# A change to a kernel

A Trainium2 kernel in raw Bass. Each change is traced through the code before it is run; then its result is given, and at the end why.

## The inputs

From the reference program:

~~~python
kernel_name = 'mk_xattn_ffn_d2_seqx_r8_3f48c3'
~~~

The reference program's inputs, by name, type and shape:

~~~text
x: float32 [16, 64, 512]
ctx_4096: float32 [16, 64, 512]
L0_ffn_U1: float32 [512, 128]
L0_ffn_V1: float32 [128, 2752]
L0_ffn_U2: float32 [1376, 128]
L0_ffn_V2: float32 [128, 512]
L0_ffn_b1: float32 [2752]
L0_ffn_b2: float32 [512]
L1_xattn_Wq: float32 [1536, 512]
L1_xattn_Wk: float32 [384, 512]
L1_xattn_Wv: float32 [384, 512]
L1_xattn_Wo: float32 [512, 1536]
L1_ffn_gate_w: float32 [16, 512]
L1_ffn_bias: float32 [16]
L1_ffn_Wg: float32 [16, 256, 512]
L1_ffn_Wu: float32 [16, 256, 512]
L1_ffn_Wd: float32 [16, 512, 256]
L1_ffn_Sg: float32 [256, 512]
L1_ffn_Su: float32 [256, 512]
L1_ffn_Sd: float32 [512, 256]
~~~

## The kernel

This version passes the check below. Parts that the changes do not touch are left out, as marked.

~~~python
from contextlib import ExitStack
import concourse.bass as bass
from concourse import mybir
F32 = mybir.dt.float32
I32 = mybir.dt.int32
U32 = mybir.dt.uint32
ALU = mybir.AluOpType
ACT = mybir.ActivationFunctionType
AX_X = mybir.AxisListType.X
P = 128
B, S, D = 16, 64, 512
T = B * S
J = T // P
KC = D // P
DH = 8
RANK, INTER = 128, 1376
NF = -(-INTER // P)
LASTF = INTER - (NF - 1) * P
G, HG, HD = 4, 4, 96
NQT = G * 3
E, I, TOPK = 16, 256, 4
EW = (KC + I // P) * D
COLS = (48, 48, 48, 48, E, E)
COL0 = (0, 48, 96, 144, 192, 208)
TW = 224
TILES = T * TOPK // P + E - 1
RING = 4
EARLY = 4
EPS = 1e-5
SCALE = float(HD) ** -0.5
def build(nc, x_d, ctx_d, ctxT_d, cst_d, u1_d, v1_d, u2_d, v2_d, b1_d, b2_d,
          wq_d, wk_d, wv_d, wo_d, gw_d, gb_d, we_d, ws_d, free_d, out_d):
    slot_d = nc.dram_tensor("slot_rows", ((P + 1) * P, D), F32, kind="Internal").ap()
    blocks_d = slot_d.rearrange("(c p) d -> c p d", p=P)
    id_d = nc.dram_tensor("slots", (P, 2 * P), F32, kind="Internal").ap()
    with ExitStack() as stack:
        def sb(name, shape, dt=F32):
            return stack.enter_context(nc.sbuf_tensor(name, shape, dt))
        def sem(name):
            return stack.enter_context(nc.semaphore(name))
# ... lines 41 to 48 left out
        zrow = sb("zrow", [P, 2, D])
        ident, blk8, tri, ones = (cst[:, i * P:(i + 1) * P] for i in range(4))
        c0 = 4 * P
        iota16 = cst[:, c0:c0 + 16]
# ... lines 53 to 135 left out
        ringi = sb("ringi", [P, E], I32)
        idrow = sb("idrow", [P, P, 2])
        ids = sb("ids", [P, P + 1], I32)
        wts = sb("wts", [P, P + 1])
        sidx = sb("sidx", [P, 2], I32)
        blank = rq[:, 7168:8192]
        ps = stack.enter_context(nc.psum_tensor("ps", [P, 8, 512], F32))
# ... lines 143 to 206 left out
        s_tab = sem("tables_done")
        s_idl = sem("slot_tokens_loaded")
        s_idt = sem("slot_tokens_transposed")
        s_ids = sem("slot_tokens_ready")
        s_hg = sem("shared_gate_up_done")
        s_hraw = sem("shared_gate_up_kept")
# ... lines 213 to 225 left out
        s_esil = sem("expert_silu_done")
        s_ez = sem("expert_act_done")
        s_tz = sem("act_transposed")
        s_tzc = sem("act_copied")
# ... lines 230 to 243 left out
        def unit():
            return ("kv", fill.pop(0))
# ... lines 246 to 267 left out
        for h in range(2):
            beside = {0: [(1, 6), (1, 7)], 1: [(2, j) for j in range(4)]}[h]
            for c in range(NF):
                prog.append(("f_gu", h, c))
                if h == 1 and c < 2:
                    prog += [("f_out", j) for j in ((1, 2), (3,))[c]]
                if c:
                    prog.append(("f_z", h, c - 1))
                i = c // 2
                if c % 2 == 0 and i < len(beside):
                    if beside[i] != (1, 6):
                        prog.append(("ln_stat", *beside[i]))
                if c % 2 == 1 and i < len(beside):
                    prog.append(("ln_z", *beside[i]))
                if c % 2 == 0 and 1 <= i <= len(beside):
                    prog.append(("ln_t", *beside[i - 1]))
            prog += [("f_z", h, NF - 1), ("f_oz", h)]
# ... lines 285 to 300 left out
        NU = 2 * B
        tail_of = ((10, 1, "ln_z"), (11, 2, "ln_t"), (12, 1, "gate"), (13, 1, "place"))
        WAY = [((7, 0, "op0"), (9, 0, "op1"), (9, 1, "ln_stat")) + tail_of,
# ... lines 304 to 306 left out
        def way(n, place):
            here = [(what, 3, j) if what[:3] == "ln_" else (what, j)
                    for j in range(J) for off, at, what in WAY[(j >= 4) + (j >= 5)] if at == place and n == 4 * j + off]
            prog.extend(sorted(here, key=lambda step: step[0] != "ln_z"))
        BESIDE = {25: (0,), 28: (1,), 29: (2,)}
        since = len(prog)
        for n in range(NU + 1):
# ... lines 314 to 321 left out
            q, r = n // 8, n % 8
            if q < 3 and r % 2 == 0:
                prog.append(("q", q + 1, r // 2))
            way(n, 0)
# ... lines 326 to 338 left out
        def order(kinds):
            return {step: i for i, step in enumerate(p for p in prog if p[0] in kinds)}
        TRN = order(("a_t", "ln_t", "t", "gate", "place", "count"))
        KVN = order(("kv",))
        LNN = order(("ln_z",))
        STN = order(("a_stat", "ln_stat"))
        block = stack.enter_context(nc.Block())
        def halves(unit):
            return slice(S * unit[-1], S * unit[-1] + S)
        def shared_down(j):
            return ps[:, (6 if j < J - 2 else 4) + j % 2, :]
# ... lines 350 to 422 left out
        def _(pool):
            def link(ins, n=[0]):
                n[0] += 1
                ins.then_inc(chain_p, 1)
                pool.wait_ge(chain_p, n[0])
# ... lines 428 to 433 left out
            def root(col):
                stats[0] += 1
                pool.wait_ge(s_stat, stats[0])
                link(pool.tensor_scalar(ve[:, col:col + 1], mv[:, col, 1:2], EPS, None, ALU.add))
                pool.tensor_tensor(rstd[:, col:col + 1], ve[:, col:col + 1], half[:, :], ALU.pow).then_inc(s_rstd, 1)
            def place_ids(j):
                for k in range(TOPK):
                    if j:
                        pool.wait_ge(s_sc[k], 16 * j)
                    pool.indirect_dma_start(
                        out=id_d.rearrange("a (b c) -> (a b) c", c=2),
                        out_offset=bass.IndirectOffsetOnAxis(ap=sloti[:, j, k:k + 1], axis=0),
                        in_=tokw[:, j, k, :], in_offset=None).then_inc(s_sc[k], 16)
            for step in prog:
# ... lines 448 to 453 left out
                elif step[0] == "ln_stat":
                    root(J * step[1] + step[2])
                    if step[1] == 3 and step[2] >= J - 2:
                        place_ids(step[2] - 2)
                elif step[0] == "ln_z" and step[1] == 1:
                    j = step[2]
                    if j == 0:
# ... lines 461 to 480 left out
            for k in range(TOPK):
                pool.wait_ge(s_sc[k], 16 * J)
            pool.dma_start(idrow[:, :, :].rearrange("p a c -> p (a c)"), id_d).then_inc(s_idl, 16)
            pool.wait_ge(s_tabl, 1)
            pool.wait_ge(s_tab, 1)
            pool.wait_ge(s_ids, 1)
            pool.wait_ge(s_free, 1)
            pool.wait_ge(s_pad, 16)
            pool.wait_ge(s_out, 16 * J)
            def add_rows(i, par, before):
                col = pool.value_load(tab[0:1, bass.ds(i, 1)], min_val=0, max_val=P)
                if not isinstance(i, int) or i >= 2:
                    pool.wait_ge(s_ys[par], i * 8 if par == 0 else i * 8 - 8)
                pool.tensor_copy(sidx[:, par:par + 1], ids[:, bass.ds(col, 1)]).then_inc(s_si, 1)
                if before is not None:
                    pool.wait_ge(s_ys[1 - par], before)
# ... lines 497 to 502 left out
            def rows_before(i):
                return pool.value_load(tab[0:1, bass.ds(i + COL0[3], 1)], min_val=16, max_val=8 * TILES + 16)
# ... lines 505 to 515 left out
        def _(act):
# ... lines 517 to 523 left out
            def copied(step, dst):
                n = TRN[step]
                act.wait_ge(s_tr, n + 1)
                act.copy(dst, ps[:, n % 2, :] if len(dst.shape) == 2 else
                         ps[:, n % 2, :].rearrange("p (k t) -> p k t", k=KC)).then_inc(s_trc, 1)
            def out_rows(j):
                act.wait_ge(s_x4, j + 1)
                act.dma_start(out_d[j * P:(j + 1) * P, :], xr[:, j, :]).then_inc(s_out, 16)
            for step in prog:
# ... lines 533 to 556 left out
                elif kind == "kv":
# ... lines 558 to 561 left out
                    if unit[0] == "k":
                        _, t, h, _ = unit
                        bs = slice(8 * h, 8 * h + 8)
                        act.copy(kT[0:HD, t, bs, halves(unit)],
                                 bank[0:HD, :].rearrange("p (b s) -> p b s", b=8))
                        act.copy(kT[32 * t:32 * t + 32, 3, bs, halves(unit)],
                                 bank[HD:P, :].rearrange("p (b s) -> p b s", b=8)).then_inc(s_prc, 1)
                    else:
                        j = unit[1]
                        act.copy(v[halves(unit), 2 * j, :], bank[0:S, 0:G * HD])
                        act.copy(v[halves(unit), 2 * j + 1, :], bank[S:P, 0:G * HD]).then_inc(s_prc, 1)
                elif kind == "f_in":
                    h = step[1]
                    act.wait_ge(s_pt, h + 1)
                    act.copy(pT, ps[:, 7, :]).then_inc(s_ptc, 1)
                elif kind == "f_gu":
                    _, h, c = step
# ... lines 579 to 587 left out
                elif kind == "f_oz":
                    act.wait_ge(s_oz, step[1] + 1)
                    act.copy(oz, ps[:, 6, :]).then_inc(s_ozc, 1)
                elif kind == "q":
                    _, q, g = step
                    if q == 1 and g == 0:
                        act.wait_ge(s_fill, 5 * 16)
                    act.wait_ge(s_q, 4 * q + g + 1)
                    act.copy(qT[0:HD, q % 2, :, 4 * g:4 * g + 3, :].rearrange("p b h s -> p h b s"),
                             ps[0:HD, 4:6, :].rearrange("p a b -> p (a b)")[:, 0:768]
                             .rearrange("p (h b s) -> p h b s", h=3, b=4)).then_inc(s_qca, 1)
# ... lines 599 to 603 left out
                    for u in range(4):
                        e = act.activation(prob[:, n % 2, u, :], ps[:, 2 + n % 2, u * P:(u + 1) * P], ACT.Exp,
                                           bias=snm[:, n % 4, u:u + 1], scale=SCALE,
                                           accum_out=ssum[:, n % 4, u:u + 1])
                    e.then_inc(s_p, 1)
                elif kind == "t":
                    n = step[1]
                    if n >= 2:
                        act.wait_ge(s_o, n - 1)
                    copied(step, probT[:, n % 2, :])
                elif kind == "gate":
                    j = step[1]
                    n = TRN[step]
                    act.wait_ge(s_tr, n + 1)
                    if j:
                        act.wait_ge(s_mk, j)
                    act.activation(gsc[:, 0, :], ps[:, n % 2, 0:E], ACT.Exp, scale=-1.0).then_inc(s_trc, 1)
                elif kind in ("place", "count"):
                    n = TRN[step]
                    act.wait_ge(s_tr, n + 1)
                    if kind == "count":
                        act.copy(nE, ps[:, n % 2, 0:E]).then_inc(s_trc, 1)
                    else:
                        if step[1]:
                            act.wait_ge(s_sl, step[1])
                        act.copy(pos[:, :], ps[:, n % 2, 0:E]).then_inc(s_trc, 1)
                elif kind == "sh_gu":
                    j = step[1]
                    act.wait_ge(s_hg, j + 1)
                    if j < EARLY:
                        act.copy(graw[:, j, :], ps[:, 4 + j % 2, :]).then_inc(s_hraw, 1)
                    else:
                        act.wait_ge(s_hz, j - 1)
                        act.activation(sg[:, j % 2, :], ps[:, 4 + j % 2, 0:I], ACT.Silu).then_inc(s_hsil, 1)
                elif kind == "sh_silu":
                    j = step[1]
                    act.wait_ge(s_hraw, j + 1)
                    if j >= 2:
                        act.wait_ge(s_hz, j - 1)
                    act.activation(sg[:, j % 2, :], graw[:, j, 0:I], ACT.Silu).then_inc(s_hsil, 1)
                elif kind == "sh_t":
                    j = step[1]
                    act.wait_ge(s_ht, j + 1)
                    act.copy(zgT[:, j % 2, :], ps[:, 2 + j % 2, 0:I]).then_inc(s_htc, 1)
                elif kind == "tables":
                    act.wait_ge(s_tabt, 1)
                    act.copy(tab[:, :], ps[0:1, 1, 0:TW]).then_inc(s_tab, 1)
                elif kind == "sh_d" and step[1] >= 3:
                    out_rows(step[1] - 3)
            def x_copy(i, par):
                act.wait_ge(s_tx, i + 1)
                act.copy(xT[:, par, :], ps[:, par, :]).then_inc(s_txc, 1)
            def z_copy(i, par):
                act.wait_ge(s_tz, i + 1)
                act.copy(zgT[:, par, :], ps[:, 2 + par, 0:I]).then_inc(s_tzc, 1)
            def silu(i, par):
                act.wait_ge(s_eg, i + 1)
                act.activation(sg[:, par, :], ps[:, 4 + par, 0:I], ACT.Silu).then_inc(s_esil, 1)
            def x_load(i, par):
                block_of = act.value_load(tab[0:1, bass.ds(i, 1)], min_val=0, max_val=P)
                act.wait_ge(s_tx, i - 1)
                act.dma_start(xrow[:, par, :], blocks_d[bass.ds(block_of, 1), :, :].rearrange("a p d -> (a p) d"))\
                    .then_inc(s_gx[par], 16)
            x_copy(0, 0)
            act.wait_ge(s_tabl, 1)
            act.wait_ge(s_tab, 1)
            tail = act.value_load(head[0:1, 4:5], min_val=28, max_val=TILES - 3)
            def act_step(i, par, more=True):
                x_copy(i + 1, 1 - par)
                if not isinstance(i, int) or i:
                    z_copy(i - 1, 1 - par)
                if more:
                    x_load(i + 3, 1 - par)
                silu(i, par)
            x_load(2, 0)
            act_step(0, 0)
            act.wait_ge(s_idt, 1)
            act.copy(ids[:, 0:P], ps[:, 7, 0:P])
            act.copy(wts[:, 0:P], ps[:, 7, P:2 * P]).then_inc(s_ids, 1)
            for i in range(1, 4):
                act_step(i, i % 2)
            with act.Fori(4, tail, 2) as n:
                act_step(n, 0)
                act_step(n + 1, 1)
            act_step(tail, 0)
            act_step(tail + 1, 1, more=False)
            act_step(tail + 2, 0, more=False)
            z_copy(tail + 2, 0)
            silu(tail + 3, 1)
            z_copy(tail + 3, 1)
        @block.vector
        def _(dve):
            count = [0]
            def link(ins):
                count[0] += 1
                ins.then_inc(chain_v, 1)
                dve.wait_ge(chain_v, count[0])
            def probs(n):
                dve.wait_ge(s_p, n + 1)
                link(dve.reciprocal(srs[:, n % 4, :], ssum[:, n % 4, :]))
                dve.tensor_tensor(prob[:, n % 2, :, :], prob[:, n % 2, :, :],
                                  srs[:, n % 4, :].rearrange("p (u a) -> p u a", a=1).to_broadcast((P, 4, P)),
                                  ALU.mult).then_inc(s_pn, 1)
            def pick(row, j, to):
                link(dve.tensor_tensor(ohs[:, :, :], onehot[:, j, :, :],
                                       row.rearrange("p (a e) -> p a e", a=1).to_broadcast((P, TOPK, E)), ALU.mult))
                link(dve.tensor_reduce(to, ohs[:, :, :], AX_X, ALU.add))
            nt, used, endT, startT, ordi, ordx, skip, one, tmp = (tb[:, i, :] for i in range(1, 10))
            hit = tt[:, 0:E]
            ue = tt[:, E:2 * E]
            eu = tt[:, 2 * E:3 * E]
            def chosen(to, row, op, key, values):
                link(dve.scalar_tensor_tensor(hit, row, key, values, op, ALU.mult))
                return dve.tensor_reduce(to, hit, AX_X, ALU.add)
            def route_loads():
                dve.wait_ge(s_trc, TRN[("count",)] + 1)
                g8 = tt[:, 0:E * 8].rearrange("p (e m) -> p e m", m=8)
                link(dve.tensor_tensor(g8, nE.rearrange("p (e a) -> p e a", a=1).to_broadcast((P, E, 8)),
                                       m128.rearrange("p (a m) -> p a m", a=1).to_broadcast((P, E, 8)), ALU.is_gt))
                link(dve.tensor_reduce(nt, g8, AX_X, ALU.add))
                link(dve.tensor_scalar(used, nt, 0.0, None, ALU.is_gt))
                link(dve.tensor_tensor_scan(ordi, one, used, 0.0, ALU.mult, ALU.add))
                link(dve.tensor_tensor(ordx, ordi, used, ALU.subtract))
                link(dve.tensor_tensor(ue, used, iota16, ALU.mult))
                link(chosen(tf[:, 0:1], ordx, ALU.is_equal, 0.0, ue))
                link(chosen(tf[:, 1:2], ordx, ALU.is_equal, 1.0, ue))
                link(dve.tensor_copy(tf[:, 2:3], ordi[:, E - 1:E]))
                link(dve.tensor_tensor_scan(endT, one, nt, 0.0, ALU.mult, ALU.add))
                half_tiles = tt[:, 3 * E:3 * E + 24]
                link(dve.tensor_scalar(half_tiles, odd24, endT[:, E - 1:E], None, ALU.is_le))
                link(dve.tensor_reduce(tf[:, 5:6], half_tiles, AX_X, ALU.add))
                link(dve.tensor_scalar(tf[:, 3:4], tf[:, 5:6], 2.0, -5.0, ALU.mult, ALU.add))
                link(dve.tensor_scalar(tf[:, 4:5], tf[:, 5:6], 2.0, -4.0, ALU.mult, ALU.add))
                dve.tensor_copy(head[:, 0:5], tf[:, 0:5]).then_inc(s_tabl, 1)
            def route_columns():
                behind = tf[:, 6:7]
                order = tf[:, 7:8]
                link(dve.tensor_scalar(skip[:, 1:E], nt[:, 0:E - 1], -1.0, float(T // P), ALU.mult, ALU.add))
                link(dve.tensor_tensor(startT, endT, nt, ALU.subtract))
                link(dve.tensor_tensor(eu, endT, used, ALU.mult))
                link(dve.tensor_scalar(behind, part, endT[:, E - 1:E], None, ALU.is_ge))
                link(chosen(cols[:, 0:1], startT, ALU.is_le, part, skip))
                link(dve.tensor_scalar(cols[:, 0:1], cols[:, 0:1], part, float(P), ALU.add, ALU.min))
                link(dve.scalar_tensor_tensor(cols[:, 0:1], behind, float(P), cols[:, 0:1], ALU.mult, ALU.max))
                link(chosen(cols[:, 1:2], startT, ALU.is_le, part, used))
                link(dve.tensor_scalar(order, cols[:, 1:2], -1.0, None, ALU.add))
                link(chosen(cols[:, 2:3], iota16, ALU.is_equal, order, ringo))
                link(chosen(cols[:, 3:4], startT, ALU.is_equal, part, used))
                link(dve.tensor_tensor(cols[:, 3:4], cols[:, 3:4], behind, ALU.max))
                link(dve.tensor_scalar(cols[:, 3:4], cols[:, 3:4], 16.0, landed, ALU.mult, ALU.add))
                link(chosen(cols[:, 4:5], ordx, ALU.is_equal, part, ue))
                chosen(cols[:, 5:6], ordx, ALU.is_equal, part4, eu).then_inc(s_tabc, 1)
            def stat(col, src):
                link(dve.bn_stats(st[:, col % 2, :], src))
                dve.bn_aggr(mv[:, col, :], st[:, col % 2, :]).then_inc(s_stat, 1)
            for step in prog:
# ... lines 760 to 826 left out
                elif kind == "q":
                    _, q, g = step
                    if q == 1 and g == 0:
                        dve.wait_ge(s_fill, 5 * 16)
                    dve.wait_ge(s_q, 4 * q + g + 1)
# ... lines 832 to 846 left out
                elif kind == "pv":
# ... lines 848 to 851 left out
                    dve.wait_ge(s_o, n + 1)
                    if j >= 2 and b % 2 == 0 and hf == 0:
                        dve.wait_ge(s_op, j - 1)
                    src = ps[:, 6, :].rearrange("p (g h q) -> p g h q", g=2, h=HG)
                    dst = oT[:, j % 2, 6 * hf:6 * hf + 6, side].rearrange("p (g t) q -> p g t q", g=2)
                    for g in range(2):
                        dve.tensor_copy(dst[0:HD, g, :, :], src[0:HD, g, 0:3, :])
                    for t in range(3):
                        c = dve.tensor_copy(dst[HD:P, :, t, :], src[32 * t:32 * t + 32, :, 3, :])
                    c.then_inc(s_oc, 1)
                elif kind == "op1":
                    j = step[1]
                    dve.wait_ge(s_op, j + 1)
                    dve.tensor_tensor(xr[:, j, :], ps[:, 7, :], xr[:, j, :], ALU.add).then_inc(s_x3, 1)
                elif kind == "gate_v":
                    j = step[1]
                    if j == 0:
                        dve.wait_ge(s_small, 32)
                        dve.wait_ge(s_tables, 16)
                        dve.wait_ge(s_ms, 3)
                        link(dve.tensor_copy(tokw[:, :, :, 0],
                                             tokid[:, 0:J].rearrange("p (j a) -> p j a", a=1).to_broadcast((P, J, TOPK))))
                        link(dve.tensor_copy(ids[:, P:P + 1], tokid[:, J:J + 1]))
                        link(dve.tensor_copy(ringi[:, :], ringo))
                        link(dve.memset(one, 1.0))
                        link(dve.memset(skip[:, 0:1], 0.0))
                        dve.memset(wts[:, P:P + 1], 0.0).then_inc(s_free, 1)
                    dve.wait_ge(s_trc, TRN[("gate", j)] + 1)
                    link(dve.tensor_scalar(gsc[:, 1, :], gsc[:, 0, :], 1.0, None, ALU.add))
                    link(dve.reciprocal(gsc[:, 2, :], gsc[:, 1, :]))
                    link(dve.tensor_tensor(gsc[:, 3, :], gsc[:, 2, :], gb[:, :], ALU.add))
                    link(dve.max(top8[:, :], gsc[:, 3, :]))
                    link(dve.max_index(idx8[:, :], top8[:, :], gsc[:, 3, :]))
                    link(dve.tensor_copy(idxf[:, :], idx8[:, :]))
                    link(dve.tensor_tensor(onehot[:, j, :, :],
                                           idxf[:, 0:TOPK].rearrange("p (k a) -> p k a", a=1).to_broadcast((P, TOPK, E)),
                                           iota16.rearrange("p (a e) -> p a e", a=1).to_broadcast((P, TOPK, E)),
                                           ALU.is_equal))
                    link(dve.tensor_reduce(mask[:, j, :], onehot[:, j, :, :].rearrange("p k e -> p e k"), AX_X, ALU.add))
                    dve.tensor_tensor(mcum[:, j + 1, :], mcum[:, j, :], mask[:, j, :], ALU.add).then_inc(s_mk, 1)
                    link(dve.tensor_reduce(wsum[:, :], top8[:, 0:TOPK], AX_X, ALU.add))
                    link(dve.tensor_scalar(wsum[:, :], wsum[:, :], 1e-20, None, ALU.add))
                    link(dve.reciprocal(wsum[:, :], wsum[:, :]))
                    link(dve.tensor_scalar(tokw[:, j, :, 1], top8[:, 0:TOPK], wsum[:, 0:1], None, ALU.mult))
                elif kind == "place":
                    j = step[1]
                    dve.wait_ge(s_trc, TRN[step] + 1)
                    dve.wait_ge(s_mk, j + 1)
                    link(dve.tensor_tensor(slot[:, :], pos[:, :], iota16c, ALU.add))
                    pick(slot[:, :], j, slotf[:, :])
                    dve.tensor_copy(sloti[:, j, :], slotf[:, :]).then_inc(s_sl, 1)
                elif kind == "route":
                    (route_loads, route_columns)[step[1]]()
                elif kind == "sh_silu":
                    j = step[1]
                    dve.wait_ge(s_hsil, j + 1)
                    dve.tensor_tensor(zs[:, j, :], graw[:, j, I:2 * I], sg[:, j % 2, :], ALU.mult).then_inc(s_hz, 1)
                elif kind == "sh_gu" and step[1] >= EARLY:
                    j = step[1]
                    dve.wait_ge(s_hsil, j + 1)
                    dve.tensor_tensor(zs[:, j, :], ps[:, 4 + j % 2, I:2 * I], sg[:, j % 2, :],
                                      ALU.mult).then_inc(s_hz, 1)
                elif kind == "sh_d":
                    j = step[1]
                    dve.wait_ge(s_hd, j + 1)
                    dve.wait_ge(s_x3, j + 1)
                    dve.tensor_tensor(xr[:, j, :], shared_down(j), xr[:, j, :], ALU.add).then_inc(s_x4, 1)
            def mul(i, par):
                dve.wait_ge(s_esil, i + 1)
                dve.tensor_tensor(zg[:, par, :], ps[:, 4 + par, I:2 * I], sg[:, par, :], ALU.mult).then_inc(s_ez, 1)
            def column(i):
                return dve.value_load(tab[0:1, bass.ds(i, 1)], min_val=0, max_val=P)
            def y_copy(i, par):
                col = column(i)
                dve.wait_ge(s_ed, i + 2)
                if not isinstance(i, int) or i >= 2:
                    dve.wait_ge(s_ys[par], i * 8 if par == 0 else i * 8 - 8)
                dve.tensor_scalar(yrow[:, par, :], ps[:, 6 + par, :], wts[:, bass.ds(col, 1)], None,
                                  ALU.mult).then_inc(s_yc, 1)
            dve.wait_ge(s_tabl, 1)
            tail = dve.value_load(head[0:1, 4:5], min_val=28, max_val=TILES - 3)
            for i in range(4):
                if i == 2:
                    dve.wait_ge(s_ids, 1)
                if i >= 2:
                    y_copy(i - 2, i % 2)
                mul(i, i % 2)
            with dve.Fori(4, tail + 4, 2) as n:
                for i, par in ((n, 0), (n + 1, 1)):
                    y_copy(i - 2, par)
                    mul(i, par)
            for i in (0, 1):
                y_copy(tail + 2 + i, i)
        @block.tensor
        def _(pe):
            pe.wait_ge(s_cst, 16)
            def tbank(step):
                n = TRN[step]
                if n >= 2:
                    pe.wait_ge(s_trc, n - 1)
                return ps[:, n % 2, :]
            def transposes(bank, src, n):
                for c in range(n):
                    mm = pe.transpose(bank[:, c * P:(c + 1) * P], src[:, c * P:(c + 1) * P], ident)
                return mm
            def normed(layer, j):
                pe.wait_ge(s_trc, TRN[("ln_t", layer, j)] + 1)
            def dense(out, lhs, rhs, n):
                for k in range(n):
                    mm = pe.matmul(out, lhs(k), rhs(k), start=(k == 0), stop=(k == n - 1))
                return mm
            for step in prog:
                kind = step[0]
                if kind == "a_t":
                    j = step[1]
                    pe.wait_ge(s_ek, j + 1)
                    transposes(tbank(step), ek[:, j % 2, :], KC).then_inc(s_tr, 1)
                elif kind == "a_kvs":
                    j = step[1]
                    pe.wait_ge(s_trc, TRN[("a_t", j)] + 1)
                    pe.wait_ge(s_ct[j // 2], 16)
                    if j >= 2:
                        pe.wait_ge(s_kvm, j - 1)
                    dense(ps[:, 2 + j % 2, 0:P], lambda k: ekT[:, j % 2, k * P:(k + 1) * P],
                          lambda k: ctxT[:, k, j * P:(j + 1) * P], KC).then_inc(s_kvs, 1)
                elif kind == "a_out":
                    j = step[1]
                    pe.wait_ge(s_kvm, j + 1)
                    pe.wait_ge(s_eq, j + 1)
                    if j:
                        pe.wait_ge(s_ac, j)
                    pe.matmul(ps[:, 4, :], kvm[:, j % 2, :], eq[:, j % 2, :], start=True, stop=True)
                    pe.matmul(ps[:, 5, :], blk8, eq[:, j % 2, :], start=True, stop=True).then_inc(s_a, 1)
                elif kind == "kv":
                    unit = step[1]
                    n = KVN[step]
                    lat = unit[-1]
                    src = zT if lat else ctxT
                    js = range(4 * unit[2], 4 * unit[2] + 4) if unit[0] == "k" else (unit[1],)
                    if n >= 2:
                        pe.wait_ge(s_prc, n - 1)
                    if n == len(ctx_units):
                        pe.wait_ge(s_x2, J)
                    if lat:
                        for j in js:
                            normed(2, j)
                    else:
                        for j in js[::2]:
                            pe.wait_ge(s_ct[j // 2], 16)
                    if unit[0] == "k":
                        pe.wait_ge(s_wk, 16)
                        t, h = unit[1:3]
                        dense(ps[:, 6 + n % 2, :], lambda k: wk[:, k, t * P:(t + 1) * P],
                              lambda k: src[:, k, h * 512:(h + 1) * 512], KC).then_inc(s_pr, 1)
                    else:
                        pe.wait_ge(s_wv, 16)
                        j = unit[1]
                        dense(ps[:, 6 + n % 2, 0:G * HD], lambda k: src[:, k, j * P:(j + 1) * P],
                              lambda k: wv[:, k, :], KC).then_inc(s_pr, 1)
                elif kind == "ln_t":
                    n = LNN[("ln_z", *step[1:])]
                    pe.wait_ge(s_z, n + 1)
                    transposes(tbank(step), zrow[:, n % 2, :], KC).then_inc(s_tr, 1)
# ... lines 1015 to 1038 left out
                elif kind == "f_z":
# ... lines 1040 to 1043 left out
                    if (h, c) == (1, 0):
                        pe.wait_ge(s_x2, 3)
                    mm = pe.matmul(ps[:, 6, :], u2[0:m, c, :], ha[0:m, n % 2, :], start=(c == 0), stop=(c == NF - 1))
                    if c == NF - 1:
                        mm.then_inc(s_oz, 1)
                elif kind == "f_out":
                    j = step[1]
# ... lines 1051 to 1057 left out
                elif kind == "q":
# ... lines 1059 to 1068 left out
                    for t in range(3):
                        mm = dense(ps[:, 4 + t // 2, 256 * (t % 2):256 * (t % 2) + 256],
                                   lambda k: wq[:, k, (3 * g + t) * P:(3 * g + t + 1) * P],
                                   lambda k: zT[:, k, 256 * q:256 * q + 256], KC)
                    mm.then_inc(s_q, 1)
                elif kind == "s":
                    n = step[1]
# ... lines 1076 to 1083 left out
                    for u in range(4):
                        g = 2 * hf + u // 2
                        h0 = 4 * g + 2 * (u % 2)
                        mm = pe.matmul(ps[:, 2 + n % 2, u * P:(u + 1) * P],
                                       qT[0:HD, q % 2, b % 4, h0:h0 + 2, :].rearrange("p h s -> p (h s)"), kT[0:HD, g, b, :],
                                       start=True, stop=True)
                    mm.then_inc(s_s, 1)
                elif kind == "t":
                    n = step[1]
                    pe.wait_ge(s_pn, n + 1)
                    transposes(tbank(step), prob[:, n % 2, :, :].rearrange("p u s -> p (u s)"), 4).then_inc(s_tr, 1)
                elif kind == "pv":
# ... lines 1096 to 1100 left out
                    for g in range(2):
                        c0 = HD * (2 * hf + g)
                        mm = pe.matmul(ps[0:HD, 6, 256 * g:256 * g + 256], v[:, b, c0:c0 + HD],
                                       probT[:, n % 2, 256 * g:256 * g + 256], start=True, stop=True)
                    mm.then_inc(s_o, 1)
                elif kind in ("op0", "op1"):
                    j = step[1]
                    pe.wait_ge(s_oc, 4 * j + (3 if kind == "op0" else 4))
                    if kind == "op0":
                        if j == 0:
                            pe.wait_ge(s_wo, 16)
                        else:
                            pe.wait_ge(s_x3, j)
                    for m in range(NQT // 2 * int(kind[2]), NQT // 2 * (int(kind[2]) + 1)):
                        mm = pe.matmul(ps[:, 7, :], oT[:, j % 2, m, :], wo[:, m, :], start=(m == 0), stop=(m == NQT - 1))
                    if kind == "op1":
                        mm.then_inc(s_op, 1)
                elif kind == "gate":
                    j = step[1]
                    normed(3, j)
                    pe.wait_ge(s_small, 32)
                    dense(tbank(step)[:, 0:E], lambda k: zT[:, k, j * P:(j + 1) * P], lambda k: gw[:, k, :], KC)\
                        .then_inc(s_tr, 1)
                elif kind == "place":
                    j = step[1]
                    pe.wait_ge(s_mk, j + 1)
                    if j == 0:
                        pe.wait_ge(s_ms, 3)
                        pe.wait_ge(s_tables, 16)
                    bank = tbank(step)
                    pe.matmul(bank[:, 0:E], tri, mask[:, j, :], start=True, stop=False)
                    pe.matmul(bank[:, 0:E], ones, mcum[:, j, :], start=False, stop=True).then_inc(s_tr, 1)
                elif kind == "count":
                    pe.wait_ge(s_mk, J)
                    pe.matmul(tbank(step)[:, 0:E], ones, mcum[:, J, :], start=True, stop=True).then_inc(s_tr, 1)
                elif kind == "sh_gu":
                    j = step[1]
                    if j == 0:
                        pe.wait_ge(s_ws, 16)
                        pe.wait_ge(s_qca, 4 * G)
                        pe.wait_ge(s_qcv, 4 * G)
                    if 2 <= j < EARLY + 2:
                        pe.wait_ge(s_hraw, j - 1)
                    elif j >= 2:
                        pe.wait_ge(s_hz, j - 1)
                    normed(3, j)
                    dense(ps[:, 4 + j % 2, :], lambda k: zT[:, k, j * P:(j + 1) * P],
                          lambda k: wsh[:, k * D:(k + 1) * D], KC).then_inc(s_hg, 1)
                elif kind == "sh_t":
                    j = step[1]
                    pe.wait_ge(s_hz, j + 1)
                    if j >= 2:
                        pe.wait_ge(s_htc, j - 1)
                    if j == 0:
                        pe.wait_ge(s_p, NU)
                    transposes(ps[:, 2 + j % 2, :], zs[:, j, :], I // P).then_inc(s_ht, 1)
                elif kind == "tables":
                    pe.wait_ge(s_tabc, 1)
                    pe.wait_ge(s_trc, len(TRN))
                    for c in range(6):
                        mm = pe.matmul(ps[0:1, 1, COL0[c]:COL0[c] + COLS[c]], cols[:, c:c + 1], ident[:, 0:COLS[c]],
                                       start=True, stop=True)
                    mm.then_inc(s_tabt, 1)
                elif kind == "sh_d" and step[1] < J - 1:
                    j = step[1]
                    pe.wait_ge(s_htc, j + 1)
                    if j == 0:
                        pe.wait_ge(s_oc, NU)
                        pe.wait_ge(s_x3, J)
                    if 2 <= j < J - 2:
                        pe.wait_ge(s_x4, j - 1)
                    dense(shared_down(j), lambda c: zgT[:, j % 2, c * P:(c + 1) * P],
                          lambda c: wsh[:, (KC + c) * D:(KC + c + 1) * D], I // P).then_inc(s_hd, 1)
            def last_down():
                j = J - 1
                pe.wait_ge(s_htc, j + 1)
                dense(shared_down(j), lambda c: zgT[:, j % 2, c * P:(c + 1) * P],
                      lambda c: wsh[:, (KC + c) * D:(KC + c + 1) * D], I // P).then_inc(s_hd, 1)
            def up(sem, value):
                if not isinstance(value, int) or value > 0:
                    pe.wait_ge(sem, value)
            def rows_in(i, par):
                pe.wait_ge(s_gx[par], i * 8 + (16 if par == 0 else 8))
                up(s_txc, i - 1)
                transposes(ps[:, par, :], xrow[:, par, :], KC).then_inc(s_tx, 1)
            def slot_of(i):
                return pe.value_load(tab[0:1, bass.ds(i + 96, 1)], min_val=0, max_val=(RING - 1) * EW)
            def load_of(i):
                return pe.value_load(tab[0:1, bass.ds(i + 48, 1)], min_val=1, max_val=E)
            def gate_up(i, par, load, at):
                pe.wait_ge(s_w, load)
                pe.wait_ge(s_txc, i + 1)
                up(s_ez, i - 1)
                dense(ps[:, 4 + par, :], lambda k: xT[:, par, k * P:(k + 1) * P],
                      lambda k: ering[:, bass.ds(at + k * D, D)], KC).then_inc(s_eg, 1)
            def act_in(i, par, copied):
                pe.wait_ge(s_ez, i + 1)
                up(s_tzc, copied)
                transposes(ps[:, 2 + par, :], zg[:, par, :], I // P).then_inc(s_tz, 1)
            def down(i, par, copied, at):
                pe.wait_ge(s_tzc, i + 1)
                up(s_yc, copied)
                dense(ps[:, 6 + par, :], lambda c: zgT[:, par, c * P:(c + 1) * P],
                      lambda c: ering[:, bass.ds(at + (KC + c) * D, D)], I // P).then_inc(s_ed, 1)
            pe.wait_ge(s_tabl, 1)
            pe.wait_ge(s_tab, 1)
            first = load_of(0), slot_of(0)
            last_down()
            def pe_step(i, par, copied=None):
                later = not isinstance(i, int)
                if later or i >= 2:
                    old = slot_of(i - 2)
                load, at = (load_of(i), slot_of(i)) if later or i else first
                if later or i >= 2:
                    down(i - 2, par, i - 3 if copied is None else copied, old)
                rows_in(i + 1, 1 - par)
                if later or i:
                    act_in(i - 1, 1 - par, i - 2)
                gate_up(i, par, load, at)
            pe.wait_ge(s_trc, len(TRN))
            rows_in(0, 0)
            pe.wait_ge(s_x4, J)
            pe.sem_inc(s_ed, 1)
            pe_step(0, 0)
            pe.wait_ge(s_idl, 16)
            for c in range(2):
                mm = pe.transpose(ps[:, 7, c * P:(c + 1) * P], idrow[:, :, c], ident)
            mm.then_inc(s_idt, 1)
            pe_step(1, 1)
            pe_step(2, 0)
            pe.wait_ge(s_ids, 1)
            pe_step(3, 1)
            tail = pe.value_load(head[0:1, 4:5], min_val=28, max_val=TILES - 3)
            with pe.Fori(4, tail + 2, 2) as n:
                pe_step(n, 0)
                pe_step(n + 1, 1)
            copied = pe.value_load(head[0:1, 3:4], min_val=27, max_val=TILES - 4)
            pe_step(tail + 2, 0, copied)
            old, load, at = slot_of(tail + 1), load_of(tail + 3), slot_of(tail + 3)
            down(tail + 1, 1, tail, old)
            act_in(tail + 2, 0, tail + 1)
            gate_up(tail + 3, 1, load, at)
            old = slot_of(tail + 2)
            down(tail + 2, 0, tail + 1, old)
            act_in(tail + 3, 1, tail + 2)
            down(tail + 3, 1, tail + 2, at)
_INS = ["x", "ctx", "ctxT", "consts", "U1", "V1", "U2", "V2", "b1", "b2", "Wq", "Wk", "Wv", "Wo",
        "gate", "bias", "experts", "shared", "free_slots"]
def kernel(**inputs):
    import numpy as np
    import concourse.bacc as bacc
    from concourse import mybir as _mybir
    from concourse.bass_utils import run_bass_kernel_spmd as run
    a = {k: np.asarray(v) for k, v in inputs.items()}
    f = np.float32
    def chunks(w):
        n = w.shape[0] // P
        return np.ascontiguousarray(w.reshape(n, P, -1).transpose(1, 0, 2).reshape(P, -1))
    order = []
    for g in range(G):
        for t in range(3):
            order += [(g * HG + t) * HD + d for d in range(HD)]
            order += [(g * HG + 3) * HD + 32 * t + d for d in range(32)]
    korder = []
    for t in range(3):
        korder += [t * HD + d for d in range(HD)] + [3 * HD + 32 * t + d for d in range(32)]
    ctx = a["ctx_4096"].reshape(T, D)
    u2 = np.zeros((NF * P, RANK), f)
    u2[:INTER] = a["L0_ffn_U2"]
    b1 = np.zeros((2, NF * P), f)
    b1[:, :INTER] = a["L0_ffn_b1"].reshape(2, INTER)
    i = np.arange(P)
    cst = np.zeros((P, 4 * P + 224), f)
    cst[:, 0:P] = np.eye(P)
    cst[:, P:2 * P] = (i[:, None] // DH == i[None, :] // DH)
    cst[:, 2 * P:3 * P] = (i[:, None] < i[None, :])
    cst[:, 3 * P:4 * P] = 1
    c0 = 4 * P
    cst[:, c0:c0 + 16] = np.arange(E)
    cst[:, c0 + 32:c0 + 48] = T * np.arange(E)
    cst[:, c0 + 48:c0 + 56] = P * np.arange(8)
    cst[:, c0 + 56:c0 + 72] = (np.arange(E) % RING) * EW
    cst[:, c0 + 120:c0 + 144] = 2 * np.arange(1, 25) - 1
    cst[:, c0 + 144:c0 + 153] = P * np.arange(J + 1)[None, :] + i[:, None]
    cst[:, c0 + 153] = np.where(i % 2 == 0, 8 * i - 16, 8 * i - 8)
    cst[:, c0 + 154] = i - RING
    free = np.zeros((P, P, 2), f)
    free[:, :, 0] = T + i[None, :]
    def expert(g, u, d):
        gu = np.concatenate([g.T.reshape(KC, P, I), u.T.reshape(KC, P, I)], axis=2)
        return np.concatenate([gu.transpose(1, 0, 2).reshape(P, -1), chunks(d.T)], axis=1)
    host = {
        "x": a["x"].reshape(T, D), "ctx": ctx,
        "ctxT": ctx.T.reshape(KC, P, T).transpose(1, 0, 2),
        "consts": cst,
        "U1": chunks(a["L0_ffn_U1"]), "V1": a["L0_ffn_V1"], "U2": chunks(u2), "V2": a["L0_ffn_V2"],
        "b1": b1.reshape(2 * NF, P).T, "b2": a["L0_ffn_b2"].reshape(1, D),
        "Wq": chunks(a["L1_xattn_Wq"][order].T), "Wk": chunks(a["L1_xattn_Wk"][korder].T),
        "Wv": chunks(a["L1_xattn_Wv"].T), "Wo": chunks(a["L1_xattn_Wo"].T[order]),
        "gate": chunks(a["L1_ffn_gate_w"].T), "bias": a["L1_ffn_bias"].reshape(1, E),
        "experts": np.stack([expert(a["L1_ffn_Wg"][e], a["L1_ffn_Wu"][e], a["L1_ffn_Wd"][e]) for e in range(E)]),
        "free_slots": free.reshape(P, 2 * P),
        "shared": expert(a["L1_ffn_Sg"], a["L1_ffn_Su"], a["L1_ffn_Sd"]),
    }
    nc = bacc.Bacc("TRN2", target_bir_lowering=False, num_devices=1)
    arrays, args = {}, []
    for name in _INS:
        arr = np.ascontiguousarray(host[name])
        arrays[f"in_{name}"] = arr
        args.append(nc.dram_tensor(f"in_{name}", arr.shape, _mybir.dt.from_np(arr.dtype), kind="ExternalInput").ap())
    out = nc.dram_tensor("out", (T + P, D), F32, kind="ExternalOutput").ap()
# ... lines 1312 to 1315 left out
~~~

## The check

Each version is built for the chip and then run in the instruction-level simulator with its race detector on. The run must end, and the outputs must be finite and agree with the reference within bounds. A version can fail by a data race, a semaphore race, a deadlock, NaN or inf, wrong values, a read of memory that it has not written, or a refusal by the build. The simulator fills memory that was never written with NaN and refuses most reads of bytes that still belong to an earlier tile.

## Change 1, to the kernel above

~~~diff
--- before.py
+++ after.py
@@ -676,12 +676,12 @@
                     x_load(i + 3, 1 - par)
                 silu(i, par)
             x_load(2, 0)
-            act_step(0, 0)
+            for i in range(3):
+                act_step(i, i % 2)
             act.wait_ge(s_idt, 1)
-            act.copy(ids[:, 0:P], ps[:, 7, 0:P])
-            act.copy(wts[:, 0:P], ps[:, 7, P:2 * P]).then_inc(s_ids, 1)
-            for i in range(1, 4):
-                act_step(i, i % 2)
+            act.copy(wts[:, 0:P], ps[:, 3, I + P:I + 2 * P])
+            act.copy(ids[:, 0:P], ps[:, 3, I:I + P]).then_inc(s_ids, 1)
+            act_step(3, 1)
             with act.Fori(4, tail, 2) as n:
                 act_step(n, 0)
                 act_step(n + 1, 1)
@@ -930,12 +930,12 @@
                                   ALU.mult).then_inc(s_yc, 1)
             dve.wait_ge(s_tabl, 1)
             tail = dve.value_load(head[0:1, 4:5], min_val=28, max_val=TILES - 3)
-            for i in range(4):
-                if i == 2:
-                    dve.wait_ge(s_ids, 1)
-                if i >= 2:
-                    y_copy(i - 2, i % 2)
+            for i in range(3):
                 mul(i, i % 2)
+            dve.wait_ge(s_ids, 1)
+            y_copy(0, 0)
+            y_copy(1, 1)
+            mul(3, 1)
             with dve.Fori(4, tail + 4, 2) as n:
                 for i, par in ((n, 0), (n + 1, 1)):
                     y_copy(i - 2, par)
@@ -1222,13 +1222,12 @@
             pe.wait_ge(s_x4, J)
             pe.sem_inc(s_ed, 1)
             pe_step(0, 0)
+            pe_step(1, 1)
+            pe_step(2, 0)
             pe.wait_ge(s_idl, 16)
             for c in range(2):
-                mm = pe.transpose(ps[:, 7, c * P:(c + 1) * P], idrow[:, :, c], ident)
+                mm = pe.transpose(ps[:, 3, I + c * P:I + (c + 1) * P], idrow[:, :, c], ident)
             mm.then_inc(s_idt, 1)
-            pe_step(1, 1)
-            pe_step(2, 0)
-            pe.wait_ge(s_ids, 1)
             pe_step(3, 1)
             tail = pe.value_load(head[0:1, 4:5], min_val=28, max_val=TILES - 3)
             with pe.Fori(4, tail + 2, 2) as n:
~~~

### Trace

1. The diff, hunk by hunk.
   - ACT: `act_step(0..2)` now run before `act.wait_ge(s_idt, 1)`. The two copies read `ps[:, 3, I:I + 2P]` instead of bank 7, `wts` first and `ids` second with `s_ids`. `act_step(3, 1)` follows.
   - DVE: `mul(0..2)`, then the `s_ids` wait, then `y_copy(0, 0)`, `y_copy(1, 1)`, `mul(3, 1)`.
   - PE: `pe_step(1, 1)` and `pe_step(2, 0)` move ahead of the `s_idl` wait. The two transposes write bank 3, columns 256 to 511. `pe.wait_ge(s_ids, 1)` before `pe_step(3, 1)` is gone.

2. Shapes. I = 256 and P = 128, so the transposes write `ps[:, 3, 256:384]` and `ps[:, 3, 384:512]`. That ends exactly at the 512 fp32 of one 2 KiB bank. Transpose c=0 is the tokens and c=1 the weights. ACT reads `I:I+P` into `ids` and `I+P:I+2P` into `wts`, so the mapping agrees. ACT may read PSUM, and `ids` is I32 as before. Legal and consistent.

3. Does anything deadlock? PE first. `pe_step(1, 1)`: `rows_in(2, 0)` wants `s_gx[0]` ≥ 32 and `s_txc` ≥ 1, `act_in(0, 0)` wants `s_ez` ≥ 1, and `gate_up(1, 1)` wants `s_txc` ≥ 2. ACT gives these without `s_idt`: x_copy(0), then `act_step(0, 0)` does x_copy(1), x_load(3) and silu(0). `pe_step(2, 0)`: `down(0, 0)` wants `s_tzc` ≥ 1 from z_copy(0) in `act_step(1, 1)`. `rows_in(3, 1)` wants `s_gx[1]` ≥ 32 and `s_txc` ≥ 2. `act_in(1, 1)` wants `s_ez` ≥ 2, and `gate_up(2, 0)` wants `s_txc` ≥ 3 and `s_ez` ≥ 1. All of them come from ACT steps 0 and 1 and from `mul(0)` and `mul(1)`.

4. ACT `act_step(2, 0)`: x_copy(3) wants `s_tx` ≥ 4 from `rows_in(3, 1)`, z_copy(1) wants `s_tz` ≥ 2 from `act_in(1, 1)`, x_load(5) wants `s_tx` ≥ 4, and silu(2) wants `s_eg` ≥ 3. All are issued in `pe_step(2, 0)`, ahead of the id transposes. Then `s_idt`, then `s_ids`. DVE's `mul(2)` wants `s_esil` ≥ 3 and precedes its `s_ids` wait. `pe_step(3, 1)` needs `s_tzc` ≥ 2 for `down(1, 1)` and `s_ez` ≥ 3 for `act_in(2, 0)`, both available. In the loop, `down(2, 0)` with copied 1 needs `s_yc` ≥ 1, from `y_copy(0, 0)`, which needs only `s_ids` and `s_ed` ≥ 2. No cycle appears.

5. Does the removed PE wait on `s_ids` matter to bank 7? `down(1, 1)` writes `ps[:, 7, :]`. The id transposes and the ACT copies no longer touch bank 7, so that guard has nothing left there to protect.

6. Is bank 3 protected after the id transposes? Its next PE writer is `act_in(3, 1)` in `pe_step(4, 0)`, through `transposes(ps[:, 2 + par, :], ...)`. It waits `s_ez` ≥ 4. The fourth increment is `mul(3, 1)`, placed after DVE's `s_ids` wait, and `s_ids` rises on ACT's `ids` copy, which follows the `wts` copy. ACT is strict FIFO by the Trainium skill's page on TensorE. So the reads of columns 256 to 511 precede that write.

7. Is bank 3 protected before the id transposes? Inside `pe_step(2, 0)`, `act_in(1, 1)` writes bank 3 columns 0 to 255 and raises `s_tz` to 2. ACT then runs `z_copy(1, 1)`: `act.wait_ge(s_tz, 2)`, followed by `act.copy(zgT[:, 1, :], ps[:, 3, 0:I]).then_inc(s_tzc, 1)`. That is a read of bank 3 on all 128 partitions, and its end is `s_tzc` = 2.

8. Does PE wait for `s_tzc` = 2 before the id transposes? The PE waits between `act_in(1, 1)` and them are those of `gate_up(2, 0)` (`s_w`, `s_txc` ≥ 3, `s_ez` ≥ 1) and `s_idl` ≥ 16. `s_txc` = 3 is x_copy(2), in `act_step(1, 1)`, before z_copy(1). `s_ez` = 1 is `mul(0)`. Earlier, `down(0, 0)` asked `s_tzc` ≥ 1 only, and `act_in(1, 1)` had `up(s_tzc, 0)`, which waits for nothing. `s_idl` comes from Pool's DMA, issued after `s_sc`, ahead of Pool's later waits; it says nothing of z_copy(1). The first PE wait for `s_tzc` ≥ 2 is in `down(1, 1)`, in `pe_step(3, 1)`, after the transposes.

9. So z_copy(1) on ACT and the id transposes on PE are unordered. Columns differ, 0–255 against 256–511, yet bank and quadrants are the same. The Trainium skill's PSUM page says two engines on the same bank and quadrant at once collide even at disjoint columns, with wrong reads, and that guarding must go by bank, not address. In the usual schedule the four fp32 matmuls of `gate_up(2, 0)` sit between, so the copy may well finish first. That is timing rather than an order: a late x_copy(3) delays z_copy(1), and nothing in PE's queue would notice. This suspicion stays open and is the failure.

10. Older users of bank 3: the last `sh_t` into it is j = 7, copied by ACT before `last_down()`, which waits `s_htc` ≥ 8. Ordered. In the DVE hunk, `y_copy(0, 0)` and `y_copy(1, 1)` follow `s_ids`, so `wts` is written before they read it. `zg[:, 0]` is rewritten by `mul(2)` only after `s_eg` = 3, later on PE than `act_in(0, 0)`, so that reuse is ordered.

11. `add_rows` is partly left out. Its printed Pool prelude still waits `s_ids` ≥ 1, after both ACT copies, so the swapped copy order is harmless there.

12. Weighing. Deadlock, bounds and data mapping close. One hazard stands: PE writing the second half of bank 3 while ACT may still read its first half, with `s_tzc` ≥ 2 waited for only afterwards. No bytes overlap, so the values would likely be right in a benign schedule; a check that orders PSUM by bank should report it. The forecast is a data race of the bank-conflict kind, with some chance of passing if only overlapping bytes or actual simultaneity count.

Verdict before the run: it fails with a data race (chance of passing: 25 in 100).

### Result

The version failed with a data race.

~~~text
PsumBankConflict: PSUM bank conflict (core 0): Activation READ(ps) and the earlier PE WRITE(ps) both use PSUM bank 3, partitions 0-31, and nothing orders them: the earlier instruction is PE instruction #1133 and engine Activation is only synchronized with PE instructions through #1127.
Prior Instruction I-5628 :  PE Matmult out=[dt.float32@ps_set+1920:[[4096, 128], [1, 128]]] in=[dt.float32@cst_set:[[736, 128], [1, 128]], dt.float32@idrow_set+1:[[256, 128], [2, 128]]] start_tensor_calc=True stop_tensor_calc=True is_transpose=True tile_size=(128, 128) tile_position=(0, 0)  update:S[slot_tokens_transposed]++1
Current Instruction I-1864 : ACT TensorCopy wait:S[act_transposed]>=2 out=[dt.float32@rq_set+3328:[[8192, 128], [1, 256]]] in=[dt.float32@ps_set+1536:[[4096, 128], [1, 256]]]  update:S[act_copied]++1
~~~

## Trying a fix

Steps 7 to 9 found it. The write at `ps_set+1920` is transpose c=1, PE #1133; the read at `ps_set+1536` is `z_copy(1, 1)`, synchronized only through #1127 by `act_transposed` >= 2. Before the id transposes, PE must wait until `s_tzc` reaches 2.

~~~diff
--- before.py
+++ after.py
@@ -1226,4 +1226,5 @@
             pe_step(2, 0)
             pe.wait_ge(s_idl, 16)
+            pe.wait_ge(s_tzc, 2)
             for c in range(2):
                 mm = pe.transpose(ps[:, 3, I + c * P:I + (c + 1) * P], idrow[:, :, c], ident)
~~~

The second `s_tzc` increment is the completion of the bank 3 read, so both id transposes now follow it. It comes from `act_step(2, 0)`, before ACT waits for `s_idt`, and its inputs come from `pe_step(2, 0)` or earlier, so no cycle forms. The later write by `act_in(3, 1)` is held through `mul(3, 1)` and `s_ids`. The remaining risk is a dependency in left-out lines on the moved `s_ids`. Chance of passing: 90 in 100.

The patched version passed the check.

The run confirms that waiting for the bank 3 read before the id transposes cures the race, with no deadlock or wrong values in the simulator; the patched version was not run on a chip. The change stays whole. Given up is the possible overlap of `z_copy(1, 1)` with the id transposes: the `s_tzc` wait of `down(1, 1)` comes earlier. The added line could equally stand above the `s_idl` wait.

## Why change 1 failed

The deciding rule, on the Trainium skill's PSUM page, goes by bank and quadrant, so disjoint columns do not help. In the kernel before, the slot transposes used bank 7, which `z_copy` does not read, and PE's `s_ids` wait kept `down(1, 1)` off that bank until ACT's copies had ended.

A run on the chip can go wrong: the same page gives `PSUM_COLLISION` and wrong read data if the two accesses overlap in time. That overlap was not run.

The trace in hindsight. Steps 7 to 9 decided it, and the failing run settles the doubt in step 12 whether only overlapping bytes count.

Step 3 is false in two places. For `pe_step(1, 1)`, "ACT gives these" takes in `s_ez` ≥ 1, which DVE's `mul(0)` raises, and its list leaves out the loads: `s_gx[0]` ≥ 32 needs `x_load(2, 0)`, printed before step 0, and an earlier load. For `pe_step(2, 0)`, "All of them come from ACT steps 0 and 1 and from `mul(0)` and `mul(1)`" leaves out the first of the two loads that `s_gx[1]` ≥ 32 counts, and `x_copy(0, 0)`, printed before step 0, which the `s_txc` waits count. The first load of each parity is not printed. Step 3 also passes over the `s_w` waits of `gate_up`, and the lines that raise `s_w` are not printed. The no-deadlock finding therefore rested partly on left-out lines; the patched version ran to its end, which bears it out.

Step 8's claim about `s_idl` rests on Pool's printed prelude and holds.

To carry over. When a PSUM result is moved into the unused columns of a bank that another engine still reads, find the wait, direct or through a chain of other semaphores, that puts the new write after that reader's end, and judge by bank and quadrant rather than by column.
